# A change to a kernel

A Trainium2 kernel in Tile for eight cores. Each change is traced through the code before it is run; then its result is given, and at the end why.

## The inputs

From the reference program:

~~~python
kernel_name = 'mk_decoder_postln_d1_seqx_r8_bb0b5a'
~~~

The reference program's inputs, by name, type and shape, before any split over the cores:

~~~text
x: bfloat16 [16, 128, 128]
ctx_1024: bfloat16 [16, 128, 128]
L0_attn_Wq: bfloat16 [128, 128]
L0_attn_bq: bfloat16 [128]
L0_attn_Wk: bfloat16 [128, 128]
L0_attn_bk: bfloat16 [128]
L0_attn_Wv: bfloat16 [128, 128]
L0_attn_bv: bfloat16 [128]
L0_attn_Wo: bfloat16 [128, 128]
L0_attn_bo: bfloat16 [128]
L0_attn_Weq: bfloat16 [128, 128]
L0_attn_beq: bfloat16 [128]
L0_attn_Wek: bfloat16 [128, 128]
L0_attn_bek: bfloat16 [128]
L0_attn_amp_w: bfloat16 [16, 128]
L0_attn_amp_b: bfloat16 [16]
L0_attn_ph_w: bfloat16 [16, 128]
L0_attn_ph_b: bfloat16 [16]
L0_attn_mix_w: bfloat16 [16, 8, 8]
L0_attn_mix_b: bfloat16 [16, 8]
L0_attn_ln_g: bfloat16 [128]
L0_attn_ln_b: bfloat16 [128]
L0_xattn_Wq: bfloat16 [128, 128]
L0_xattn_bq: bfloat16 [128]
L0_xattn_Wk: bfloat16 [128, 128]
L0_xattn_bk: bfloat16 [128]
L0_xattn_Wv: bfloat16 [128, 128]
L0_xattn_bv: bfloat16 [128]
L0_xattn_Wo: bfloat16 [128, 128]
L0_xattn_bo: bfloat16 [128]
L0_ffn_gate_w: bfloat16 [16, 128]
L0_ffn_w1: bfloat16 [16, 128, 64]
L0_ffn_w3: bfloat16 [16, 128, 64]
L0_ffn_w2: bfloat16 [16, 64, 128]
~~~

## The kernel

This version passes the check below.

~~~python
from contextlib import ExitStack
import ml_dtypes
import numpy as np
from concourse import mybir
from concourse.libnrt import PhysicalAddress, get_dma_mask_from_physical, logical_to_physical_core_id
BF = mybir.dt.bfloat16
FH = mybir.dt.float16
F32 = mybir.dt.float32
ALU = mybir.AluOpType
AF = mybir.ActivationFunctionType
ET = mybir.EngineType
P = 128
H = 16
HD = 8
ISC = float(1.0 / np.sqrt(8.0))
RT = float(np.sqrt(128.0))
def input_shard_spec():
    s = (("core_a", "core_b", "hbm"), None, None)
    return {"x": s, "ctx_1024": s}
def _tables():
    p = np.arange(P)
    mask4 = ((p[:, None] % 32) // 8 == np.arange(4)[None, :]).astype(np.float32)
    blk = ((p[:, None] // 8) == np.arange(H)[None, :]).astype(np.float32)
    sel = np.zeros((P, 8, P), np.float32)
    for a in range(8):
        for q in range(P):
            sel[2 * a + q // 64, a, q] = 1.0
    pos = 2 * (p % 64) + p // 64
    dec = 0.5 * np.exp(-0.1 * np.abs(pos[:, None] - pos[None, :]).astype(np.float32))
    bf = ml_dtypes.bfloat16
    return np.concatenate([mask4, blk], axis=1).astype(bf), sel.reshape(P, 1024).astype(bf), dec.astype(np.float32)
def _eps_cols():
    e = 128e-5
    a = np.float16(np.sqrt(e))
    if float(a) ** 2 > e:
        a = np.nextafter(a, np.float16(0))
    b = np.float16(np.sqrt(e - float(a) ** 2))
    return float(a), float(b)
def kernel(tc, ins, outs):
    nc = tc.nc
    out = outs[0]
    V, S, G, T = nc.vector, nc.scalar, nc.gpsimd, nc.tensor
    tb_np, sel_np, dec_np = _tables()
    tb_d = nc.inline_tensor(tb_np, name="c_tb")
    sel_d = nc.inline_tensor(sel_np, name="c_sel")
    dec_d = nc.inline_tensor(dec_np, name="c_dec")
    with (
        tc.sbuf_pool(name="const", bufs=1) as cp,
        tc.sbuf_pool(name="work", bufs=1) as wp,
        tc.sbuf_pool(name="exps", bufs=8) as ep,
        tc.psum_pool(name="sc", bufs=4) as scp,
        tc.psum_pool(name="mm", bufs=4) as mp,
        tc.manual_schedule(),
        ExitStack() as stack,
    ):
        def row(ap):
            return ap.rearrange("(o p) -> o p", o=1)
        def col(ap):
            return ap.rearrange("(p o) -> p o", o=1)
        A = lambda k: ins["L0_attn_" + k]
        X = lambda k: ins["L0_xattn_" + k]
        def load(eng, name, shape, src, dt=BF):
            t = cp.tile(shape, dt, name=name)
            eng.dma_start(out=t[:], in_=src)
            return t
        S.preload_act_table_set("silu_and_others")
        br = cp.tile([P, 160], BF, name="br")
        V.memset(br[:], 0.0)
        ones = cp.tile([P, 256], BF, name="ones")
        V.memset(ones[:], 1.0)
        apb = br[:, 0:32]
        xvrow = br[:, 32:160]
        sp, gp = nc.sync, nc.gpsimd
        x_sb = load(sp, "x_sb", [P, 2, P], ins["x"][:, :, :].rearrange("b t d -> t b d"))
        Weq = load(gp, "Weq", [P, P], A("Weq")[:, :])
        tb = load(gp, "tb", [P, 20], tb_d[:, :])
        ident = cp.tile([P, P], BF, name="ident")
        G.memset(ident[:], 1.0)
        G.affine_select(out=ident[:], in_=ident[:], pattern=[[-1, P]], compare_op=ALU.is_equal, fill=0.0, base=0, channel_multiplier=1)
        Wek = load(sp, "Wek", [P, P], A("Wek")[:, :])
        beq = load(gp, "beq", [P, 1], col(A("beq")[:]))
        bek = load(gp, "bek", [P, 1], col(A("bek")[:]))
        Wk = load(sp, "Wk", [P, P], A("Wk")[:, :])
        Wq = load(sp, "Wq", [P, P], A("Wq")[:, :])
        apw = cp.tile([32, P], BF, name="apw")
        sp.dma_start(out=apw[0:16, :], in_=A("amp_w")[:, :])
        sp.dma_start(out=apw[16:32, :], in_=A("ph_w")[:, :])
        gp.dma_start(out=apb[0:1, 0:16], in_=row(A("amp_b")[:]))
        gp.dma_start(out=apb[0:1, 16:32], in_=row(A("ph_b")[:]))
        bqc = load(gp, "bqc", [P, 1], col(A("bq")[:]))
        mixn = load(sp, "mixn", [P, HD], A("mix_w").rearrange("h o d -> (h o) d"))
        dec = load(sp, "dec", [P, P], dec_d[:, :], F32)
        Wv = load(sp, "Wv", [P, P], A("Wv")[:, :])
        rv = cp.tile([P, 256], BF, name="rv")
        bd = cp.tile([P, H, HD], BF, name="bd")
        G.tensor_tensor(bd[:], mixn[:].unsqueeze(1).to_broadcast([P, H, HD]), tb[:, 4:20].unsqueeze(2).to_broadcast([P, H, HD]), ALU.mult)
        G.tensor_copy(rv[:, 0:P], ident[:])
        bvc = load(gp, "bvc", [P, 1], col(A("bv")[:]))
        mbc = load(gp, "mbc", [P, 1], A("mix_b")[:, :].rearrange("h (d o) -> (h d) o", o=1))
        Wo = load(sp, "Wo", [P, P], A("Wo")[:, :])
        c_sb = load(sp, "c_sb", [P, 2, P], ins["ctx_1024"][:, :, :].rearrange("b t d -> t b d"))
        xWk = load(sp, "xWk", [P, P], X("Wk")[:, :])
        xWv = load(sp, "xWv", [P, P], X("Wv")[:, :])
        lnb = load(sp, "lnb", [P, P], row(A("ln_b")[:]).to_broadcast([P, P]))
        lng = load(sp, "lng", [P, P], row(A("ln_g")[:]).to_broadcast([P, P]))
        xWq = load(sp, "xWq", [P, P], X("Wq")[:, :])
        xWo = load(sp, "xWo", [P, P], X("Wo")[:, :])
        gw = load(sp, "gw", [16, P], ins["L0_ffn_gate_w"][:, :])
        boc = load(sp, "boc", [P, 1], col(A("bo")[:]))
        xbqc = load(sp, "xbqc", [P, 1], col(X("bq")[:]))
        sp.dma_start(out=xvrow[0:1, :], in_=row(X("bv")[:]))
        xboc = load(sp, "xboc", [P, 1], col(X("bo")[:]))
        w2 = load(sp, "w2", [P, 8, P], ins["L0_ffn_w2"][:, :, :].rearrange("(a e) i o -> (e i) a o", e=2))
        sel = load(sp, "sel", [P, 8, P], sel_d[:, :].rearrange("e (a q) -> e a q", a=8))
        w1 = load(sp, "w1", [P, 16, 64], ins["L0_ffn_w1"][:, :, :].rearrange("e h i -> h e i"))
        w3 = load(sp, "w3", [P, 16, 64], ins["L0_ffn_w3"][:, :, :].rearrange("e h i -> h e i"))
        pid = cp.tile([P, P], BF, name="pid")
        V.tensor_copy(pid[:].rearrange("p (s t) -> p s t", s=2), ident[:].rearrange("p (t s) -> p s t", s=2))
        nhz = cp.tile([P, 2], F32, name="nhz")
        V.memset(nhz[:, 0:1], -0.5)
        V.memset(nhz[:, 1:2], 0.0)
        nhalf = nhz[:, 0:1]
        vaug = wp.tile([P, 2, H, 9], FH, name="vaug")
        V.memset(vaug[:, :, :, 8:9], 1.0)
        v2aug = wp.tile([P, 2, H, 9], FH, name="v2aug")
        V.memset(v2aug[:, :, :, 8:9], 1.0)
        ea, eb = _eps_cols()
        epsc = cp.tile([P, 2], FH, name="epsc")
        V.memset(epsc[:], 0.0)
        V.memset(epsc[0:1, 0:1], ea)
        V.memset(epsc[0:1, 1:2], eb)
        em = [wp.tile([P, P], BF, name=f"em{b}") for b in range(2)]
        for b in range(2):
            V.memset(em[b][:], 0.0)
        every = wp.tile([64, 2, 8, 256], BF, name="every")
        V.memset(every[:, 0], 0.0)
        S.copy(every[:, 1].rearrange("p r f -> p (r f)").bitcast(F32), nhz[0:64, 1:2].to_broadcast([64, 1024]))
        def tps(srcs, name="ps_t", dt=BF, idn=None):
            ps = mp.tile([P, len(srcs), P], dt, name=name, tag="mm")
            for i, s in enumerate(srcs):
                T.transpose(ps[:, i, : s.shape[0]], s, ident[: s.shape[0], : s.shape[0]])
            return ps
        def flat(t):
            return t.rearrange("p a b -> p (a b)")
        identh = cp.tile([P, P], FH, name="identh")
        V.tensor_copy(identh[:], ident[:])
        cen = cp.tile([P, P], BF, name="cen")
        V.tensor_scalar(cen[:], ident[:], -1.0 / P, None, ALU.add)
        cenh = cp.tile([P, P], FH, name="cenh")
        V.tensor_scalar(cenh[:], ident[:], -1.0 / P, None, ALU.add)
        xT = cp.tile([P, 2, P], BF, name="xT")
        xTf = flat(xT[:])
        psx = mp.tile([P, 2, P], F32, name="psx", tag="mm")
        for b in range(2):
            T.matmul(psx[:, b, :], lhsT=x_sb[:, b, :], rhs=pid[:], start=True, stop=True)
        V.tensor_copy(xT[:], psx[:])
        wA = cp.tile([P, 2, P], BF, name="wA")
        ps = tps([Wek[:], Weq[:]])
        S.copy(wA[:], ps[:])
        maskrep = cp.tile([P, 4, P], FH, name="maskrep")
        V.tensor_copy(maskrep[:], tb[:, 0:4].unsqueeze(2).to_broadcast([P, 4, P]))
        pek = scp.tile([P, 256], F32, name="pek", tag="sc")
        peq = scp.tile([P, 256], F32, name="peq", tag="sc")
        for i, t in ((1, peq), (0, pek)):
            T.matmul(t[:], lhsT=wA[:, i, :], rhs=xTf, start=True, stop=True, skip_group_check=True)
        ekT = wp.tile([P, 256], FH, name="ekT")
        eqT = wp.tile([P, 256], FH, name="eqT")
        qT = wp.tile([P, 256], FH, name="qT")
        kT = wp.tile([P, 256], FH, name="kT")
        eqm = [wp.tile([P, 4, P], FH, name=f"eqm{b}") for b in range(2)]
        qm = [wp.tile([P, 4, P], FH, name=f"qm{b}") for b in range(2)]
        q2m = [wp.tile([P, 4, P], FH, name=f"q2m{b}") for b in range(2)]
        def masked(eng, dst, src):
            eng.tensor_tensor(dst[:], src.unsqueeze(1).to_broadcast([P, 4, P]), maskrep[:], ALU.mult)
        S.activation(eqT[:], peq[:], AF.Identity, bias=beq[:])
        wA2 = cp.tile([P, 2, P], BF, name="wA2")
        ps = tps([Wk[:], Wq[:]])
        S.activation(ekT[:], pek[:], AF.Identity, bias=bek[:])
        S.copy(wA2[:], ps[:])
        masked(V, eqm[0], eqT[:, 0:P])
        ps = tps([apw[:]])
        apT = cp.tile([P, 32], BF, name="apT")
        S.copy(apT[:], ps[:, 0, 0:32])
        pk_ = mp.tile([P, 256], F32, name="pk_", tag="mm")
        pq_ = mp.tile([P, 256], F32, name="pq_", tag="mm")
        sct = {}
        ctxt = {}
        def hslice(j):
            return slice(32 * j, 32 * j + 32)
        def E(b, j):
            sc = scp.tile([P, 4, P], F32, name="sc", tag="sc")
            sct[b, j] = sc
            T.matmul(sc[:], lhsT=ekT[hslice(j), b * P : b * P + P], rhs=eqm[b][hslice(j)], start=True, stop=False, skip_group_check=True)
        def M(b, j):
            sc = sct[b, j]
            V.tensor_tensor(sc[:], sc[:], dec[:].unsqueeze(1).to_broadcast([P, 4, P]), ALU.mult)
        exs = {}
        def SM(b, j):
            sc = sct[b, j]
            T.matmul(sc[:], lhsT=kT[hslice(j), b * P : b * P + P], rhs=qm[b][hslice(j)], start=False, stop=True, skip_group_check=True)
        def EX(b, j):
            ex = ep.tile([P, 4, P], BF, name="ex")
            exs[b, j] = ex
            S.activation(ex[:], sct[b, j][:], AF.Exp, scale=ISC)
        def AVn(b):
            ctxt[b] = mp.tile([P, H, 9], F32, name="ctx", tag="mm")
        def AV(b, j, va):
            for h in range(4):
                T.matmul(ctxt[b][:, 4 * j + h, :], lhsT=exs[b, j][:, h, :], rhs=va[:, b, 4 * j + h, :], start=True, stop=True)
        def CS(b):
            for j in range(4):
                sc = scp.tile([P, 4, P], F32, name="sc", tag="sc")
                T.matmul(sc[:], lhsT=k2T[hslice(j), b * P : b * P + P], rhs=q2m[b][hslice(j)], start=True, stop=True, skip_group_check=True)
                sct[b, j] = sc
        def CX(b, j):
            ex = ep.tile([P, 4, P], BF, name="ex")
            exs[b, j] = ex
            S.activation(ex[:], sct[b, j][:], AF.Exp, scale=ISC)
        rall = wp.tile([P, 4, H], F32, name="rall")
        t12 = wp.tile([P, 2, 2, H, HD], F32, name="t12")
        D = {}
        def n1(b, slot, name):
            ctx = ctxt[b]
            r = rall[:, slot, :]
            V.reciprocal(r, ctx[:, :, 8:9].rearrange("p h o -> p (h o)"))
            cn = wp.tile([P, H, HD], FH, name="cn_" + name)
            V.tensor_tensor(cn[:], ctx[:, :, 0:8], r.unsqueeze(2).to_broadcast([P, H, HD]), ALU.mult)
            D["cn", name] = cn
        def nT(name):
            pt = mp.tile([P, P], FH, name="pt", tag="mm")
            T.transpose(pt[:], D["cn", name][:].rearrange("p h d -> p (h d)"), identh[:])
            D["pt", name] = pt
        def n2(name, eng=None):
            ct = wp.tile([P, P], FH, name="ct_" + name)
            (S.copy if eng is S else V.tensor_copy)(ct[:], D["pt", name][:])
            D["ct", name] = ct
        def opre(name, res_l, res_r, bc):
            po = mp.tile([P, 130], F32, name="po", tag="mm")
            T.matmul(po[:, 128:130], lhsT=ones[:, 0:P], rhs=epsc[:], start=True, stop=True, skip_group_check=True)
            T.matmul(po[:, 0:P], lhsT=res_l, rhs=res_r, start=True, stop=False, skip_group_check=True)
            T.matmul(po[:, 0:P], lhsT=bc[:].to_broadcast([P, P]), rhs=cen[:], start=False, stop=False, skip_group_check=True)
            D["po", name] = po
        def opr(name, wo):
            T.matmul(D["po", name][:, 0:P], lhsT=D["ct", name][:], rhs=wo, start=False, stop=True, skip_group_check=True)
        def rstd(name):
            po = D["po", name]
            junk = wp.tile([P, 130], BF, name="jk_" + name)
            ss = wp.tile([P, 1], F32, name="ss_" + name)
            S.activation(junk[:], po[:], AF.Square, accum_out=ss[:])
            rs = wp.tile([P, 1], F32, name="rs_" + name)
            G.tensor_tensor(rs[:], ss[:], nhalf, ALU.pow)
            D["rs", name] = rs
        x1T = wp.tile([P, 2, P], FH, name="x1T")
        x2T = wp.tile([P, 2, P], FH, name="x2T")
        res = wp.tile([P, 2, P], BF, name="res")
        def z1(b):
            z = wp.tile([P, P], F32, name=f"z{b}")
            V.tensor_tensor(z[:], D["po", f"s{b}"][:, 0:P], lngs[:], ALU.mult)
            D["z", b] = z
        def z2(b):
            z = D["z", b]
            V.scalar_tensor_tensor(z[:], z[:], D["rs", f"s{b}"][:], xb[:, b, :], ALU.mult, ALU.add)
        def z3(b):
            st = wp.tile([P, 6], F32, name=f"st{b}")
            V.bn_stats(st[:], D["z", b][:])
            D["st", b] = st
        def z4(b):
            mv = wp.tile([P, 2], F32, name=f"mv{b}")
            V.bn_aggr(mv[:], D["st", b][:])
            D["mv", b] = mv
        def z5(b):
            r2 = wp.tile([P, 1], F32, name=f"r2{b}")
            ve = wp.tile([P, 1], F32, name=f"ve{b}")
            V.tensor_scalar(ve[:], D["mv", b][:, 1:2], 1e-5, None, ALU.add)
            G.tensor_tensor(r2[:], ve[:], nhalf, ALU.pow)
            D["r2", b] = r2
        def x1n(b):
            x1 = wp.tile([P, P], FH, name=f"x1{b}")
            V.tensor_scalar(x1[:], D["z", b][:], D["mv", b][:, 0:1], D["r2", b][:], ALU.subtract, ALU.mult)
            pt = mp.tile([P, P], FH, name="pt", tag="mm")
            T.transpose(pt[:], x1[:], identh[:])
            D["pt", f"x1{b}"] = pt
        def x1t(b):
            V.tensor_copy(x1T[:, b, :], D["pt", f"x1{b}"][:])
            pq2 = mp.tile([P, P], F32, name="pq2", tag="mm")
            T.matmul(pq2[:], lhsT=xWqT[:], rhs=x1T[:, b, :], start=True, stop=True)
            D["pq2", b] = pq2
        def q2(b):
            V.scalar_tensor_tensor(q2m[b][:], D["pq2", b][:].unsqueeze(1).to_broadcast([P, 4, P]), xbqc[:], maskrep[:], ALU.add, ALU.mult)
        def x2n(b):
            x2 = wp.tile([P, P], FH, name=f"x2{b}")
            V.tensor_scalar(x2[:], D["po", f"c{b}"][:, 0:P], D["rs", f"c{b}"][:], RT, ALU.mult, ALU.mult)
            pt = mp.tile([P, P], FH, name="pt", tag="mm")
            T.transpose(pt[:], x2[:], identh[:])
            D["pt", f"x2{b}"] = pt
        def x2t(b):
            V.tensor_copy(x2T[:, b, :], D["pt", f"x2{b}"][:])
        def g1(b):
            pl = mp.tile([P, 16], F32, name="pl", tag="mm")
            T.matmul(pl[:], lhsT=x2T[:, b, :], rhs=gwT[:], start=True, stop=True)
            m8 = wp.tile([P, 8], F32, name=f"m8{b}")
            V.max(m8[:], pl[:])
            t = wp.tile([P, 16], F32, name=f"t{b}")
            S.activation(t[:], pl[:], AF.Tanh, scale=-1.0, bias=m8[:, 0:1])
            D["g", b] = (pl, m8, t)
        def g2(b, k):
            pl, m8, t = D["g", b]
            if k == 0:
                D["dn", b] = wp.tile([P, 16], F32, name=f"dn{b}")
                D["ev", b] = wp.tile([P, 16], F32, name=f"ev{b}")
                D["sm", b] = wp.tile([P, 1], F32, name=f"sm{b}")
            dn, ev, sm = D["dn", b], D["ev", b], D["sm", b]
            if k == 0:
                V.tensor_scalar(dn[:], t[:], 1.0, None, ALU.add)
            elif k == 1:
                V.reciprocal(dn[:], dn[:])
            elif k == 2:
                V.scalar_tensor_tensor(dn[:], t[:], 1.0, dn[:], ALU.subtract, ALU.mult)
            elif k == 3:
                V.scalar_tensor_tensor(ev[:], pl[:], m8[:, 3:4], dn[:], ALU.is_ge, ALU.mult, accum_out=sm[:])
            elif k == 4:
                V.reciprocal(sm[:], sm[:])
            else:
                V.tensor_scalar(em[b][:, 0:16], ev[:], sm[:], None, ALU.mult)
        def g3(b):
            pt = mp.tile([P, P], BF, name="pt", tag="mm")
            T.transpose(pt[:], em[b][:], ident[:])
            scT = wp.tile([P, P], BF, name=f"scT{b}")
            V.tensor_copy(scT[:], pt[:])
            D["scT", b] = scT
        def gu(b, c, n):
            t = scp.tile([P, 4, P], F32, name=n, tag="sc")
            D[n, b, c] = t
            w = w1 if n == "g" else w3
            for k in range(4):
                a = 4 * c + k
                T.matmul(t[:, k, :], lhsT=w[:, 2 * a : 2 * a + 2, :].rearrange("p e i -> p (e i)"), rhs=x2T[:, b, :], start=True, stop=True)
        def silu(b, c):
            sg = wp.tile([P, 4, P], BF, name=f"sg{b}{c}")
            S.activation(sg[:], D["g", b, c][:], AF.Silu)
            D["sg", b, c] = sg
        def uev(b, c):
            ue = wp.tile([P, 4, P], BF, name=f"ue{b}{c}")
            S.copy(ue[:], D["u", b, c][:])
            D["ue", b, c] = ue
        def mulu(b, c, eng=V):
            sg = D["sg", b, c]
            u = D["ue", b, c] if ("ue", b, c) in D else D["u", b, c]
            eng.tensor_tensor(sg[:], sg[:], u[:], ALU.mult)
        def pbm(b, c):
            pb = mp.tile([P, 4, P], F32, name="pb", tag="mm")
            for k in range(4):
                T.matmul(pb[:, k, :], lhsT=sel[:, 4 * c + k, :], rhs=D["scT", b][:], start=True, stop=True)
            D["pb", b, c] = pb
        def actm(b, c):
            act = wp.tile([P, 4, P], BF, name=f"act{b}{c}")
            V.tensor_tensor(act[:], D["sg", b, c][:], D["pb", b, c][:], ALU.mult)
            D["act", b, c] = act
        def fpre(b):
            po = mp.tile([P, 130], F32, name="po", tag="mm")
            T.matmul(po[:, 128:130], lhsT=ones[:, 0:P], rhs=epsc[:], start=True, stop=True, skip_group_check=True)
            T.matmul(po[:, 0:P], lhsT=x2T[:, b, :], rhs=cenh[:], start=True, stop=False, skip_group_check=True)
            D["po", f"f{b}"] = po
        def w2m(b, c):
            po = D["po", f"f{b}"]
            for k in range(4):
                T.matmul(po[:, 0:P], lhsT=D["act", b, c][:, k, :], rhs=w2c[:, 4 * c + k, :], start=False, stop=c == 1 and k == 3, skip_group_check=True)
        def fin(b):
            V.tensor_scalar(res[:, b, :], D["po", f"f{b}"][:, 0:P], D["rs", f"f{b}"][:], RT, ALU.mult, ALU.mult)
        def send(b):
            recv = cc.sems[b]
            for arm in tc.SwitchCoreId([ET.Pool], n=128):
                rank = arm.logical % 8
                base = arm.logical - rank
                phys = [logical_to_physical_core_id(base + r, arm.node_id_4, trn_type="TRN2") for r in range(8)]
                masks = [get_dma_mask_from_physical(p, phys[0]) for p in phys]
                pa = PhysicalAddress.from_phys(phys[0])
                for i in range(2):
                    cc.remote_dma(every[:, b, rank, i * P : i * P + P], res[64 * i : 64 * i + 64, b, :], remote_sem=recv,
                                  pid=pa.pnc, routing_id=pa.rid, dma_engine_mask=masks[rank])
                if rank == 0:
                    cc.wait_inc(recv, 2 * sum(bin(m).count("1") for m in masks), acquire=[every[:]])
            ov = out[:, :, :].rearrange("(r b) (p s) d -> b p r (s d)", b=2, s=2)
            st = (nc.scalar if b else nc.sync).dma_start(out=ov[b], in_=every[:, b])
            if b == 1:
                tc.declare_no_dep(st.ins, D["store"], reason="the two stores write disjoint rows of out")
            D["store"] = st.ins
        cc = stack.enter_context(tc.collective(replica_groups=[list(range(8))], shared_outs=[every[:]], sems=2))
        pap = mp.tile([P, 2, 2, 16], F32, name="pap", tag="mm")
        psm = mp.tile([P, P], F32, name="psm", tag="mm")
        for j in range(4):
            E(0, j)
        for b in range(2):
            o = pap[:, b].rearrange("p a h -> p (a h)")
            T.matmul(o, lhsT=xT[:, b, :], rhs=apT[:], start=True, stop=False, skip_group_check=True)
            T.matmul(o, lhsT=ones[:, 0:P], rhs=apb, start=False, stop=True, skip_group_check=True)
        T.matmul(pk_[:], lhsT=wA2[:, 0, :], rhs=xTf, start=True, stop=True, skip_group_check=True)
        T.matmul(pq_[:], lhsT=wA2[:, 1, :], rhs=xTf, start=True, stop=True, skip_group_check=True)
        T.matmul(psm[:], lhsT=bd[:].rearrange("p h d -> p (h d)"), rhs=ident[:], start=True, stop=True)
        ta = wp.tile([P, 2, 16], F32, name="ta")
        th = wp.tile([P, 2, 16], F32, name="th")
        s1 = wp.tile([P, 2, 16], F32, name="s1")
        s2 = wp.tile([P, 2, 16], F32, name="s2")
        S.activation(th[:], pap[:, :, 1, :], AF.Tanh)
        S.activation(ta[:], pap[:, :, 0, :], AF.Tanh, scale=0.5)
        S.activation(s1[:], th[:], AF.Sin, scale=3.1415925)
        S.activation(s2[:], th[:], AF.Sin, scale=3.1415925 / 2)
        S.copy(kT[:], pk_[:])
        S.activation(qT[:], pq_[:], AF.Identity, bias=bqc[:])
        S.preload_act_table_set("exp_and_others")
        M(0, 0)
        M(0, 1)
        V.tensor_copy(rv[:, P:256], psm[:])
        psv = mp.tile([P, 256], F32, name="psv", tag="mm")
        T.matmul(psv[:], lhsT=Wv[:], rhs=rv[:], start=True, stop=True)
        wV = cp.tile([P, 256], FH, name="wV")
        S.copy(wV[:], psv[:])
        masked(G, eqm[1], eqT[:, P:256])
        c12 = wp.tile([P, 2, 2, 16], F32, name="c12")
        aa = wp.tile([P, 2, 16], F32, name="aa")
        G.tensor_scalar(aa[:], ta[:], 1.0, 0.15, ALU.add, ALU.mult)
        G.tensor_tensor(s2[:], s2[:], s2[:], ALU.mult)
        G.tensor_scalar(s2[:], s2[:], -2.0, 1.0, ALU.mult, ALU.add)
        G.tensor_tensor(c12[:, :, 0, :], s2[:], aa[:], ALU.mult)
        G.tensor_tensor(c12[:, :, 1, :], s1[:], aa[:], ALU.mult)
        lngs = cp.tile([P, P], F32, name="lngs")
        G.tensor_scalar(lngs[:], lng[:], RT, None, ALU.mult)
        masked(V, qm[0], qT[:, 0:P])
        pvs = [mp.tile([P, 256], F32, name="pv", tag="mm") for _ in range(2)]
        def pvpre(b):
            pv = pvs[b]
            T.matmul(pv[:], lhsT=bvc[:].to_broadcast([P, P]), rhs=rv[:], start=True, stop=False, skip_group_check=True)
            T.matmul(pv[:, 128:256], lhsT=mbc[:].to_broadcast([P, P]), rhs=ident[:], start=False, stop=False, skip_group_check=True)
        def pvm(b):
            T.matmul(pvs[b][:], lhsT=xT[:, b, :], rhs=wV[:], start=False, stop=True, skip_group_check=True)
        SM(0, 0)
        SM(0, 1)
        EX(0, 0)
        M(0, 2)
        M(0, 3)
        EX(0, 1)
        pvpre(0)
        SM(0, 2)
        pvm(0)
        SM(0, 3)
        masked(V, qm[1], qT[:, P:256])
        EX(0, 2)
        EX(0, 3)
        def vmix1(b):
            sup = pvs[b][:, 128:256].rearrange("p (h d) -> p h d", d=8)
            for a, lo, hi, off in ((1, 1, 8, -1), (1, 0, 1, 7), (0, 0, 8, 0)):
                V.tensor_tensor(t12[:, b, a, :, lo:hi], sup[:, :, lo + off : hi + off],
                                c12[:, b, a, :].unsqueeze(2).to_broadcast([P, H, hi - lo]), ALU.mult)
            G.tensor_tensor(t12[:, b, 0], t12[:, b, 0], t12[:, b, 1], ALU.add)
        def vmix3(b):
            V.tensor_tensor(vaug[:, b, :, 0:8], pvs[b][:, 0:128].rearrange("p (h d) -> p h d", d=8), t12[:, b, 0], ALU.add)
        vmix1(0)
        E(1, 0)
        M(1, 0)
        E(1, 1)
        M(1, 1)
        wOc = cp.tile([P, P], FH, name="wOc")
        psw = mp.tile([P, P], F32, name="psw", tag="mm")
        E(1, 2)
        pvpre(1)
        pvm(1)
        T.matmul(psw[:], lhsT=Wo[:], rhs=cen[:], start=True, stop=True)
        vmix3(0)
        SM(1, 0)
        S.copy(wOc[:], psw[:])
        E(1, 3)
        EX(1, 0)
        M(1, 2)
        SM(1, 1)
        EX(1, 1)
        M(1, 3)
        SM(1, 2)
        AVn(0)
        for j in range(4):
            AV(0, j, vaug)
        EX(1, 2)
        vmix1(1)
        SM(1, 3)
        n1(0, 0, "s0")
        EX(1, 3)
        psb = mp.tile([P, 2, P], F32, name="psb", tag="mm")
        T.matmul(psb[:], lhsT=pid[:], rhs=x_sb[:], start=True, stop=False)
        T.matmul(psb[:], lhsT=ident[:], rhs=lnb[:].unsqueeze(1).to_broadcast([P, 2, P]), start=False, stop=True)
        xb = wp.tile([P, 2, P], F32, name="xb")
        S.copy(xb[:], psb[:])
        nT("s0")
        vmix3(1)
        n2("s0")
        opre("s0", xT[:, 0, :], cen[:], boc)
        opr("s0", wOc[:])
        AVn(1)
        for j in range(4):
            AV(1, j, vaug)
        rstd("s0")
        wB = cp.tile([P, 2, P], BF, name="wB")
        ps = tps([xWk[:], xWv[:]])
        S.copy(wB[:], ps[:])
        z1(0)
        n1(1, 1, "s1")
        nT("s1")
        opre("s1", xT[:, 1, :], cen[:], boc)
        z2(0)
        z3(0)
        n2("s1")
        opr("s1", wOc[:])
        z4(0)
        z5(0)
        rstd("s1")
        cT = cp.tile([P, 2, P], BF, name="cT")
        ps = tps([c_sb[:, 0, :], c_sb[:, 1, :]])
        S.copy(cT[:], ps[:])
        psw = tps([xWq[:]])
        xWqT = cp.tile([P, P], BF, name="xWqT")
        S.copy(xWqT[:], psw[:, 0, :])
        z1(1)
        x1n(0)
        z2(1)
        x1t(0)
        z3(1)
        z4(1)
        z5(1)
        w2t = cp.tile([P, 8, 64], F32, name="w2t")
        w2s = cp.tile([P, 8, 1], F32, name="w2s")
        G.tensor_tensor(w2t[:], w2[:, :, 0:64], w2[:, :, 64:128], ALU.add)
        for n in (32, 16, 8, 4, 2):
            G.tensor_tensor(w2t[:, :, 0:n], w2t[:, :, 0:n], w2t[:, :, n : 2 * n], ALU.add)
        G.tensor_tensor(w2s[:], w2t[:, :, 0:1], w2t[:, :, 1:2], ALU.add)
        G.tensor_scalar(w2s[:], w2s[:], 1.0 / P, None, ALU.mult)
        pk2 = mp.tile([P, 256], F32, name="pk2", tag="mm")
        T.matmul(pk2[:], lhsT=wB[:, 0, :], rhs=flat(cT[:]), start=True, stop=True)
        k2T = wp.tile([P, 256], FH, name="k2T")
        S.copy(k2T[:], pk2[:])
        q2(0)
        CS(0)
        x1n(1)
        pv2 = mp.tile([P, 2, P], F32, name="pv2", tag="mm")
        for b in range(2):
            T.matmul(pv2[:, b, :], lhsT=ones[:, 0:P], rhs=xvrow, start=True, stop=False, skip_group_check=True)
            T.matmul(pv2[:, b, :], lhsT=cT[:, b, :], rhs=wB[:, 1, :], start=False, stop=True, skip_group_check=True)
        x1t(1)
        for j in range(4):
            CX(0, j)
        q2(1)
        V.tensor_copy(v2aug[:, :, :, 0:8], pv2[:].rearrange("p b (h d) -> p b h d", d=8))
        CS(1)
        AVn(0)
        for j in range(4):
            AV(0, j, v2aug)
        xWoc = cp.tile([P, P], FH, name="xWoc")
        psw = mp.tile([P, P], F32, name="psw", tag="mm")
        T.matmul(psw[:], lhsT=xWo[:], rhs=cen[:], start=True, stop=True)
        S.copy(xWoc[:], psw[:])
        n1(0, 2, "c0")
        nT("c0")
        n2("c0")
        opre("c0", x1T[:, 0, :], cenh[:], xboc)
        opr("c0", xWoc[:])
        psw = tps([gw[:]])
        CX(1, 0)
        CX(1, 1)
        w2c = cp.tile([P, 8, P], FH, name="w2c")
        G.tensor_tensor(w2c[:, 0:4], w2[:, 0:4], w2s[:, 0:4].to_broadcast([P, 4, P]), ALU.subtract)
        rstd("c0")
        G.tensor_tensor(w2c[:, 4:8], w2[:, 4:8], w2s[:, 4:8].to_broadcast([P, 4, P]), ALU.subtract)
        CX(1, 2)
        CX(1, 3)
        gwT = cp.tile([P, 16], BF, name="gwT")
        S.activation(gwT[:], psw[:, 0, 0:16], AF.Copy, scale=0.5)
        S.preload_act_table_set("silu_and_others")
        x2n(0)
        AVn(1)
        for j in range(4):
            AV(1, j, v2aug)
        x2t(0)
        n1(1, 3, "c1")
        g1(0)
        nT("c1")
        gu(0, 0, "g")
        n2("c1")
        opre("c1", x1T[:, 1, :], cenh[:], xboc)
        opr("c1", xWoc[:])
        gu(0, 0, "u")
        silu(0, 0)
        rstd("c1")
        for k in range(6):
            g2(0, k)
        gu(0, 1, "g")
        uev(0, 0)
        silu(0, 1)
        gu(0, 1, "u")
        g3(0)
        x2n(1)
        x2t(1)
        uev(0, 1)
        mulu(0, 0, G)
        mulu(0, 1, G)
        g1(1)
        gu(1, 0, "g")
        gu(1, 0, "u")
        silu(1, 0)
        for k in range(4):
            g2(1, k)
        pbm(0, 0)
        uev(1, 0)
        actm(0, 0)
        gu(1, 1, "g")
        pbm(0, 1)
        gu(1, 1, "u")
        silu(1, 1)
        g2(1, 4)
        g2(1, 5)
        g3(1)
        actm(0, 1)
        uev(1, 1)
        mulu(1, 0)
        pbm(1, 0)
        fpre(0)
        w2m(0, 0)
        w2m(0, 1)
        actm(1, 0)
        pbm(1, 1)
        rstd("f0")
        mulu(1, 1)
        actm(1, 1)
        fpre(1)
        w2m(1, 0)
        w2m(1, 1)
        fin(0)
        send(0)
        rstd("f1")
        fin(1)
        send(1)
~~~

## The check

Each version is built for the chip and then run in the instruction-level simulator with its race detector on. The run must end, and the outputs must be finite and agree with the reference within bounds. A version can fail by a data race, a semaphore race, a deadlock, NaN or inf, wrong values, a read of memory that it has not written, or a refusal by the build. The simulator fills memory that was never written with NaN and refuses most reads of bytes that still belong to an earlier tile. Tile gives a tile its slot at its first write; tiles of one tag take their slots in the order in which the code first writes them, while other ready work may be reordered; a deadlock over slots is found when the kernel is built. The race detector takes semaphore waits and drains, with what follows from them, as order. Queue order serves between TensorE's matmuls and transposes, except in the row-tile case below; on another engine it does not order a compute instruction's write after an earlier compute instruction's read, whatever the distance. It also counts as data races, when nothing orders them, two engines on one PSUM bank and 32-partition quadrant, reads included; two matmuls from different row tiles of one tiling mode into one bank and quadrant; and two Pool instructions in which different Q7 cores both read or both write the same 16 partitions, the cores being counted from each operand's start partition. A wait on an engine's compute instruction covers its earlier compute instructions. Most reads of SBUF or PSUM bytes last written under another tensor's name are refused, padding included.

## Change 1, to the kernel above

~~~diff
--- before.py
+++ after.py
@@ -72,11 +72,11 @@
         xvrow = br[:, 32:160]
         sp, gp = nc.sync, nc.gpsimd
         x_sb = load(sp, "x_sb", [P, 2, P], ins["x"][:, :, :].rearrange("b t d -> t b d"))
-        Weq = load(gp, "Weq", [P, P], A("Weq")[:, :])
-        tb = load(gp, "tb", [P, 20], tb_d[:, :])
         ident = cp.tile([P, P], BF, name="ident")
         G.memset(ident[:], 1.0)
         G.affine_select(out=ident[:], in_=ident[:], pattern=[[-1, P]], compare_op=ALU.is_equal, fill=0.0, base=0, channel_multiplier=1)
+        Weq = load(gp, "Weq", [P, P], A("Weq")[:, :])
+        tb = load(gp, "tb", [P, 20], tb_d[:, :])
         Wek = load(sp, "Wek", [P, P], A("Wek")[:, :])
         beq = load(gp, "beq", [P, 1], col(A("beq")[:]))
         bek = load(gp, "bek", [P, 1], col(A("bek")[:]))
@@ -133,8 +133,6 @@
         for b in range(2):
             V.memset(em[b][:], 0.0)
         every = wp.tile([64, 2, 8, 256], BF, name="every")
-        V.memset(every[:, 0], 0.0)
-        S.copy(every[:, 1].rearrange("p r f -> p (r f)").bitcast(F32), nhz[0:64, 1:2].to_broadcast([64, 1024]))
         def tps(srcs, name="ps_t", dt=BF, idn=None):
             ps = mp.tile([P, len(srcs), P], dt, name=name, tag="mm")
             for i, s in enumerate(srcs):
@@ -234,8 +232,8 @@
             ct = wp.tile([P, P], FH, name="ct_" + name)
             (S.copy if eng is S else V.tensor_copy)(ct[:], D["pt", name][:])
             D["ct", name] = ct
-        def opre(name, res_l, res_r, bc):
-            po = mp.tile([P, 130], F32, name="po", tag="mm")
+        def opre(name, res_l, res_r, bc, pool=mp, tag="mm"):
+            po = pool.tile([P, 130], F32, name="po", tag=tag)
             T.matmul(po[:, 128:130], lhsT=ones[:, 0:P], rhs=epsc[:], start=True, stop=True, skip_group_check=True)
             T.matmul(po[:, 0:P], lhsT=res_l, rhs=res_r, start=True, stop=False, skip_group_check=True)
             T.matmul(po[:, 0:P], lhsT=bc[:].to_broadcast([P, P]), rhs=cen[:], start=False, stop=False, skip_group_check=True)
@@ -322,11 +320,13 @@
                 V.reciprocal(sm[:], sm[:])
             else:
                 V.tensor_scalar(em[b][:, 0:16], ev[:], sm[:], None, ALU.mult)
-        def g3(b):
+        def g3a(b):
             pt = mp.tile([P, P], BF, name="pt", tag="mm")
             T.transpose(pt[:], em[b][:], ident[:])
+            D["gpt", b] = pt
+        def g3b(b):
             scT = wp.tile([P, P], BF, name=f"scT{b}")
-            V.tensor_copy(scT[:], pt[:])
+            V.tensor_copy(scT[:], D["gpt", b][:])
             D["scT", b] = scT
         def gu(b, c, n):
             t = scp.tile([P, 4, P], F32, name=n, tag="sc")
@@ -385,7 +385,6 @@
             if b == 1:
                 tc.declare_no_dep(st.ins, D["store"], reason="the two stores write disjoint rows of out")
             D["store"] = st.ins
-        cc = stack.enter_context(tc.collective(replica_groups=[list(range(8))], shared_outs=[every[:]], sems=2))
         pap = mp.tile([P, 2, 2, 16], F32, name="pap", tag="mm")
         psm = mp.tile([P, P], F32, name="psm", tag="mm")
         for j in range(4):
@@ -425,7 +424,9 @@
         G.tensor_tensor(c12[:, :, 1, :], s1[:], aa[:], ALU.mult)
         lngs = cp.tile([P, P], F32, name="lngs")
         G.tensor_scalar(lngs[:], lng[:], RT, None, ALU.mult)
+        G.memset(every[:, 0].rearrange("p r f -> p (r f)").bitcast(F32), 0.0)
         masked(V, qm[0], qT[:, 0:P])
+        psw = mp.tile([P, P], F32, name="psw", tag="mm")
         pvs = [mp.tile([P, 256], F32, name="pv", tag="mm") for _ in range(2)]
         def pvpre(b):
             pv = pvs[b]
@@ -433,13 +434,13 @@
             T.matmul(pv[:, 128:256], lhsT=mbc[:].to_broadcast([P, P]), rhs=ident[:], start=False, stop=False, skip_group_check=True)
         def pvm(b):
             T.matmul(pvs[b][:], lhsT=xT[:, b, :], rhs=wV[:], start=False, stop=True, skip_group_check=True)
+        pvpre(0)
         SM(0, 0)
         SM(0, 1)
         EX(0, 0)
         M(0, 2)
         M(0, 3)
         EX(0, 1)
-        pvpre(0)
         SM(0, 2)
         pvm(0)
         SM(0, 3)
@@ -460,7 +461,6 @@
         E(1, 1)
         M(1, 1)
         wOc = cp.tile([P, P], FH, name="wOc")
-        psw = mp.tile([P, P], F32, name="psw", tag="mm")
         E(1, 2)
         pvpre(1)
         pvm(1)
@@ -480,30 +480,32 @@
             AV(0, j, vaug)
         EX(1, 2)
         vmix1(1)
+        G.memset(every[:, 1].rearrange("p r f -> p (r f)").bitcast(F32), 0.0)
+        cc = stack.enter_context(tc.collective(replica_groups=[list(range(8))], shared_outs=[every[:]], sems=2))
         SM(1, 3)
         n1(0, 0, "s0")
-        EX(1, 3)
-        psb = mp.tile([P, 2, P], F32, name="psb", tag="mm")
-        T.matmul(psb[:], lhsT=pid[:], rhs=x_sb[:], start=True, stop=False)
-        T.matmul(psb[:], lhsT=ident[:], rhs=lnb[:].unsqueeze(1).to_broadcast([P, 2, P]), start=False, stop=True)
-        xb = wp.tile([P, 2, P], F32, name="xb")
-        S.copy(xb[:], psb[:])
+        opre("s0", xT[:, 0, :], cen[:], boc, scp, "sc")
         nT("s0")
         vmix3(1)
         n2("s0")
-        opre("s0", xT[:, 0, :], cen[:], boc)
         opr("s0", wOc[:])
+        EX(1, 3)
+        psb = scp.tile([P, 2, P], F32, name="psb", tag="sc")
+        T.matmul(psb[:], lhsT=pid[:], rhs=x_sb[:], start=True, stop=False)
+        T.matmul(psb[:], lhsT=ident[:], rhs=lnb[:].unsqueeze(1).to_broadcast([P, 2, P]), start=False, stop=True)
+        rstd("s0")
         AVn(1)
         for j in range(4):
             AV(1, j, vaug)
-        rstd("s0")
+        opre("s1", xT[:, 1, :], cen[:], boc, scp, "sc")
+        xb = wp.tile([P, 2, P], F32, name="xb")
+        S.copy(xb[:], psb[:])
         wB = cp.tile([P, 2, P], BF, name="wB")
         ps = tps([xWk[:], xWv[:]])
         S.copy(wB[:], ps[:])
         z1(0)
         n1(1, 1, "s1")
         nT("s1")
-        opre("s1", xT[:, 1, :], cen[:], boc)
         z2(0)
         z3(0)
         n2("s1")
@@ -593,39 +595,39 @@
         uev(0, 0)
         silu(0, 1)
         gu(0, 1, "u")
-        g3(0)
+        g3a(0)
         x2n(1)
+        g3b(0)
         x2t(1)
         uev(0, 1)
         mulu(0, 0, G)
         mulu(0, 1, G)
+        pbm(0, 0)
         g1(1)
         gu(1, 0, "g")
         gu(1, 0, "u")
         silu(1, 0)
-        for k in range(4):
+        actm(0, 0)
+        for k in range(6):
             g2(1, k)
-        pbm(0, 0)
         uev(1, 0)
-        actm(0, 0)
         gu(1, 1, "g")
         pbm(0, 1)
         gu(1, 1, "u")
         silu(1, 1)
-        g2(1, 4)
-        g2(1, 5)
-        g3(1)
+        g3a(1)
         actm(0, 1)
+        g3b(1)
         uev(1, 1)
         mulu(1, 0)
         pbm(1, 0)
         fpre(0)
         w2m(0, 0)
         w2m(0, 1)
+        mulu(1, 1)
         actm(1, 0)
         pbm(1, 1)
         rstd("f0")
-        mulu(1, 1)
         actm(1, 1)
         fpre(1)
         w2m(1, 0)
~~~

### Trace

1. The hunks in order.
 - `Weq` and `tb` loads now follow the `ident` build on Pool.
 - The Vector and ScalarE zero fills of `every` are gone.
 - `opre` takes a pool and a tag.
 - `g3` splits into `g3a` (transpose, tag mm) and `g3b` (copy to `scT`).
 - `tc.collective` leaves its early place.
 - A Pool memset fills `every[:, 0]`.
 - The tile() call of `psw` moves up, and `pvpre(0)` moves ahead of `SM(0, 0)`.
 - A Pool memset fills `every[:, 1]`, followed by the collective.
 - The po tiles of s0 and s1, and `psb`, go to tag sc; EX(1,3), `rstd("s0")` and the `xb` copy move.
 - In the tail, `g3a`/`g3b`, `pbm(0, 0)`, `actm(0, 0)`, `g2(1, k)` and `mulu(1, 1)` move.

2. The loads. `ident` is written by `G.memset` and `G.affine_select` before any read. `tb` is first read by the `bd` product and `Weq` by `tps([Wek[:], Weq[:]])`, both further down. Each load still precedes its reader under its own name.

3. Who writes `every` now? `every[:, 0]` is a [64, 8, 256] bf16 slice: 2048 bf16, or 1024 fp32 per partition. `rearrange("p r f -> p (r f)")` is contiguous and bitcast makes [64, 1024] fp32. Slice 1 starts 4096 bytes further, so fp32 alignment holds. A GpSimd memset in SBUF is legal, and zero bits are zero in bf16. The two memsets fill all 64 × 2 × 8 × 256 elements. On the cores that receive nothing, the store `in_=every[:, b]` still reads written bytes. `nhz[:, 1:2]` loses its reader, which harms nothing; `nhalf` is column 0.

4. Can a peer's remote write meet a late memset on rank 0? The line `cc = stack.enter_context(tc.collective(... shared_outs=[every[:]], sems=2))` names the whole tensor, and both memsets stand before it, one after `lngs`, the other directly in front. The declaration therefore still follows every local write. The neighbour is now on Pool, where the Trainium skill's GPSIMD page warns that consecutive Pool instructions are not a barrier between the Q7 cores and that completion must be waited on. The ready signal thus needs the memset's completion, which Tile derives from the tracked access to `every`. The lowering of the collective is not printed; the printed order gives it the dependency. `send` reads `cc` only at its call, after the assignment.

5. Pool neighbours of the memsets. Before the first is the `lngs` product, after it `vmix1(0)`'s add on `t12`; the second follows `vmix1(1)`'s add. No bytes are shared with `every`, and all operands start at partition 0, so cores keep to their own partitions.

6. Tag mm around `pvpre(0)`. First writes run pap, pk_, pq_, psm, psv, pv0, pv1, psw. At psv, the readers of pap (`th`, `ta`), pk_ (`kT`), pq_ (`qT`) and psm (`rv`) are already written in the code. At pv0, `wV` has read psv, so no earlier tile has a reader still to come. Then pv1 makes two live and psw three. Does the early tile() of `psw` take a slot? No: its first write is still the `Wo` matmul. `pvpre(0)` reads `bvc`, `mbc` and `rv`; the `rv[:, P:256]` copy stands earlier. No reassignment of `psw` lies between its tile() and its use.

7. Tag sc, four banks. E(1,0) to E(1,3) reuse E(0,0) to E(0,3), whose EX reads stand earlier. At po s0, EX(1,0), EX(1,1) and EX(1,2) have been issued, and only sc(1,3) has a later reader: one live, po s0 makes two. Next `EX(1, 3)`; then `psb`: live po s0 and psb. Then po s1: three. Could CS(0) starve? Its four tiles come after `rstd("s0")`, `z1(0)`, the `xb` copy, `opr("s1")`, `rstd("s1")` and `z1(1)`, so all three have had their last access. Counting closes: no write waits on an instruction behind it.

8. Engine order in that region. PE: opre s0, `nT("s0")` (waits n1 on Vector), opr s0 (waits n2), psb, AV(1,j), opre s1. ScalarE: EX(1,2), EX(1,3), the Square of s0 (waits opr s0), the `xb` copy. EX(1,3) waits SM(1,3), ahead of opr s0 on PE. AV(1,j) also needs `vmix3(1)`, which Vector issues before `n2("s0")`; Vector's `vmix3(1)` needs the Pool add and pv1, both earlier. The cross-waits go backwards only. `xb` is written before `z2(0)` reads it.

9. Bits in the relocated po. 130 fp32 is 520 bytes, within one 2 KiB bank. The eps matmul writes columns 128:130; the next `start=True` clears bits over the bank. The Trainium skill's PSUM page says that clears bits and not data, so the eps columns stay for the Square. Later matmuls add on columns 0:128 whose bits are set. `psb` likewise opens with a full-width start. Distinct live tiles hold distinct banks.

10. Tail, mm. At `g3a(0)`: po c1 and gpt0. `x2n(1)` reads po c1, then writes pt: gpt0 and pt live. `g3b(0)` frees gpt0 and `x2t(1)` frees pt. `pbm(0, 0)` has `scT0` from `g3b(0)`; pl(1) makes two; `actm(0, 0)` frees pb. pb(0,1), then gpt1: two. pb(1,0), po f0: two; `actm(1, 0)` frees the first, pb(1,1) enters, and `fpre(1)` makes at most two. Never above four.

11. Tail, data. `actm(0, 0)` needs `mulu(0, 0, G)`, issued earlier, which needs `uev(0, 0)` and `silu(0, 0)`. `g2(1, k)` for k 0 to 5 keeps its order and completes `em[1]` before `g3a(1)`. `mulu(1, 1)` has `uev(1, 1)` before it and `actm(1, 1)` after it. In sc, gu(1,0,g) needs silu(0,0), and gu(1,0,u) needs uev(0,0), both earlier. No circular wait appears.

12. Weighing. Arithmetic is unchanged, both tag counts stay within four, and every moved read follows its writer. The riskiest new access is the Pool memset of `every[:, 1]` directly before peers may write; `shared_outs=[every[:]]` on the following line closes it. The forecast is a pass, the remaining doubt lying in the unprinted collective entry.

Verdict before the run: it passes the check (chance of passing: 83 in 100).

### Result

The version passed the check.

## Why change 1 passed

A near version failed with a data race:

~~~text
concourse.bass_interp.WorkerRaceCondition: Worker process crashed during simulation: 1 (exit code 1)
Worker 1 raised bass_rust.RaceCondition: Multi-core race on every_206: prior op issued by core 0, current op issued by core 4 (detected on core 0)
WRITE(every_206) without proper synchronization with prior op WRITE(every_206) which is core 0 Pool instruction #26, but this WRITE is only synchronized with core 0 Pool instructions through #7.
Prior Instruction I-306 :  PL Memset wait:S[DMAHOSTGEN0_88]>=16 out=[dt.float32@every_206_set:[[2048, 64], [1, 1024]]] mode=Const constant=0  update:S[Pool_88]++1 layer=timed_kernel
[cut]
~~~

From that version to this one:

~~~diff
--- before.py
+++ after.py
@@ -386,5 +386,4 @@
                 tc.declare_no_dep(st.ins, D["store"], reason="the two stores write disjoint rows of out")
             D["store"] = st.ins
-        cc = stack.enter_context(tc.collective(replica_groups=[list(range(8))], shared_outs=[every[:]], sems=2))
         pap = mp.tile([P, 2, 2, 16], F32, name="pap", tag="mm")
         psm = mp.tile([P, P], F32, name="psm", tag="mm")
@@ -483,4 +482,5 @@
         vmix1(1)
         G.memset(every[:, 1].rearrange("p r f -> p (r f)").bitcast(F32), 0.0)
+        cc = stack.enter_context(tc.collective(replica_groups=[list(range(8))], shared_outs=[every[:]], sems=2))
         SM(1, 3)
         n1(0, 0, "s0")
~~~

The place most easily broken is the zero fill of `every`, which peers write remotely: every core's `cc.remote_dma(every[:, b, rank, ...` targets `phys[0]`, so core 0 must have finished its own fill before core 4 may write. The kernel's only announcement of that is the opening of the collective with `shared_outs=[every[:]]`.

In this version both `G.memset(every[:, 0]...)` and `G.memset(every[:, 1]...)` stand before `cc = stack.enter_context(tc.collective(...))`, so the readiness that peers wait for covers both fills.

The near version has the same memsets but opens the collective before `pap`. Its message names that: the prior op is core 0's Pool memset (1024 fp32 per partition over 64 partitions), instruction #26, while core 4's write is synchronized with core 0's Pool only through #7. Readiness had been given before the fill. Which half the memset is, the message does not say outright; likely either is exposed, since both follow the early opening.

The starting kernel could open early because its Vector and ScalarE fills stood earlier still. The deciding rule, that the opening covers only local writes traced before it, comes from the message together with the differing line. The slot counts in tags mm and sc also hold, as the pass shows.

On a chip. No chip run of this version is shown, and a pass in the simulator leaves that open.

The trace in hindsight. Step 4 decided it: both memsets precede the `tc.collective` line. It rested on the unprinted lowering of the collective, which it said; the near version's message and this pass now settle that doubt.

Step 7 holds. At po s0 sc(1,3) is the only score tile with a read still to come in code order, so po s0 makes two live, and the later counts of two and three also stand.

Step 10 holds too. `actm(0, 0)` frees pb, and pl(1) stays live until `g2(1, 3)`, which stands before `pbm(0, 1)`, so pb(0,1) and gpt1 are two and the bound of four holds.

To carry over. When a local fill of a buffer that peers write remotely is moved later, check that the line opening the collective with that buffer in `shared_outs` still stands after every local write of it.
